# A change to a kernel

A Trainium2 kernel in Tile for eight cores. Each change is traced through the code before it is run; then its result is given, and at the end why.

## The inputs

From the reference program:

~~~python
kernel_name = 'mk_decoder_preln_d1_seqx_r8_2707fd'
~~~

The reference program's inputs, by name, type and shape, before any split over the cores:

~~~text
x: bfloat16 [16, 128, 256]
fside_S2_0: bfloat16 [128]
ctx_2048: bfloat16 [16, 128, 256]
L0_attn_W_Q: bfloat16 [16, 256, 128]
L0_attn_b_Q: bfloat16 [16, 128]
L0_attn_W_K: bfloat16 [16, 256, 128]
L0_attn_b_K: bfloat16 [16, 128]
L0_attn_W_V: bfloat16 [16, 256, 128]
L0_attn_b_V: bfloat16 [16, 128]
L0_attn_W_O: bfloat16 [16, 128, 256]
L0_attn_b_O: bfloat16 [256]
L0_xattn_k: bfloat16 [16, 256]
L0_ffn_gate_w: bfloat16 [16, 256]
L0_ffn_expert_gate_up: bfloat16 [16, 352, 256]
L0_ffn_expert_down: bfloat16 [16, 256, 176]
L0_ffn_shared_gate_up: bfloat16 [1408, 256]
L0_ffn_shared_down: bfloat16 [256, 704]
L0_ffn_shared_gate_vec: bfloat16 [1, 256]
~~~

## The kernel

This version passes the check below.

~~~python
from contextlib import ExitStack
import ml_dtypes
import numpy as np
import concourse.bass as bass
from concourse import mybir
BF = mybir.dt.bfloat16
F32 = mybir.dt.float32
ACT = mybir.ActivationFunctionType
ALU = mybir.AluOpType
AX = mybir.AxisListType
BFN = ml_dtypes.bfloat16
AXES = ("core_a", "core_b", "hbm")
EPS = 1e-5
GROUP = [list(range(8))]
def input_shard_spec():
    return {
        "x": (AXES, None, None),
        "ctx_2048": (AXES, None, None),
        "L0_ffn_expert_gate_up": (AXES, None, None),
        "L0_ffn_shared_gate_up": (AXES, None),
        "L0_ffn_expert_down": (None, AXES, None),
        "L0_ffn_shared_down": (AXES, None),
    }
def _tables():
    f = np.arange(64)
    inv = 1.0 / 10000.0 ** (2 * f / 128.0)
    ang = np.outer(inv, np.arange(128))
    s0 = 128.0 ** -0.25
    cos, sin = np.tile(np.cos(ang) * s0, (2, 2)), np.tile(np.sin(ang) * s0, (2, 2))
    rope = np.concatenate([cos, sin, -sin, cos], 1)
    ident = np.eye(128)
    q = np.arange(128) % 64
    mask_a = np.where(np.arange(64)[None, :] <= q[:, None], 0.0, -1e30)
    mask_b = np.where(np.arange(128)[None, :] <= 64 + q[:, None], 0.0, -1e30)
    bd = np.kron(np.eye(16), np.ones((8, 8)))
    z = np.zeros((128, 184))
    for b in range(2):
        for j in range(8):
            z[b * 64 + j * 8:b * 64 + j * 8 + 8, 56 + b * 64 + j] = 1.0
    const = np.concatenate([ident, mask_a, mask_b, bd, z, rope], 1)
    ex = np.kron(np.eye(16), np.ones((1, 8)))
    return const.astype(BFN), ex.astype(BFN)
def kernel(tc, ins, outs):
    nc = tc.nc
    out = outs[0]
    x, ctxi, fside = ins["x"], ins["ctx_2048"], ins["fside_S2_0"]
    WQ, WK, WV, WO = (ins["L0_attn_W_" + s] for s in "QKVO")
    bQ, bK, bV, bO = (ins["L0_attn_b_" + s] for s in "QKVO")
    kx = ins["L0_xattn_k"]
    gw, egu, edn = ins["L0_ffn_gate_w"], ins["L0_ffn_expert_gate_up"], ins["L0_ffn_expert_down"]
    sgu, sdn, svec = ins["L0_ffn_shared_gate_up"], ins["L0_ffn_shared_down"], ins["L0_ffn_shared_gate_vec"]
    const_np, ex_np = _tables()
    const_d = nc.inline_tensor(const_np, name="const_tab")
    exp_d = nc.inline_tensor(ex_np, name="exp_tab")
    kpad_d = nc.dram_tensor("kpad_d", [16, 384], BF)
    sy, pe, ve, sc, gp = nc.sync, nc.tensor, nc.vector, nc.scalar, nc.gpsimd
    with ExitStack() as es:
        P1 = es.enter_context(tc.tile_pool(name="p1", bufs=1))
        W = es.enter_context(tc.tile_pool(name="work", bufs=2))
        PS = es.enter_context(tc.tile_pool(name="ps", bufs=2, space=bass.MemoryType.PSUM))
        xnat = P1.tile([128, 2, 256], BF, name="xnat")
        sy.dma_start(out=xnat[:], in_=x[:, :, :].rearrange("b q c -> q b c"))
        NC = const_np.shape[1]
        const = P1.tile([128, 632], BF, name="const")
        sc.dma_start(out=const[:], in_=const_d[:, 0:632])
        ident = const[:, 0:128]
        mask_a = const[:, 128:192]
        mask_b = const[:, 192:320]
        bd = const[:, 320:448]
        zsel = const[:, 448:632]
        brow2 = P1.tile([8, 2, 256], BF, name="brow2")
        for i, bsrc in enumerate((bQ, bK)):
            sc.dma_start(out=brow2[:, i, :], in_=bsrc[:, :].rearrange("(a b) d -> a (b d)", b=2))
        kf = P1.tile([16, 256], BF, name="kf")
        sc.dma_start(out=kf[:], in_=kx[:, :])
        ropet = P1.tile([128, 1024], BF, name="ropet")
        sc.dma_start(out=ropet[:], in_=const_d[:, 632:1656])
        rope = ropet[:].rearrange("p (e c t) -> p e c t", e=2, c=2)
        kz = P1.tile([16, 384], BF, name="kz")
        gp.memset(kz[:], 0.0)
        gp.tensor_copy(out=kz[:, 0:256], in_=kf[:, 255::-1])
        gp.dma_start(out=kpad_d[:, :], in_=kz[:])
        wqk = [P1.tile([128, 2, 2, 4, 128], BF, name=f"wqk{g}", tag=f"wqk{g}") for g in range(4)]
        wq, wk = [w[:, 0] for w in wqk], [w[:, 1] for w in wqk]
        wv = [P1.tile([128, 4, 2, 128], BF, name=f"wv{g}") for g in range(4)]
        w1r = P1.tile([88, 8, 256], BF, name="w1r", tag="w1r")
        s1r = P1.tile([88, 2, 256], BF, name="s1r")
        def ldqk(dst, src, g):
            for k in range(2):
                sy.dma_start(out=dst[g][:, k],
                             in_=src[g * 4:(g + 1) * 4].rearrange("n (p k) d -> k p n d", k=2)[k])
        def ldv(g):
            sy.dma_start(out=wv[g][:].rearrange("p n k d -> p n (k d)"),
                         in_=WV[g * 4:(g + 1) * 4].rearrange("n (p k) d -> p n (k d)", k=2))
        for h in range(2):
            for g in (2 * h, 2 * h + 1):
                ldqk(wq, WQ, g)
                ldqk(wk, WK, g)
            if h == 0:
                brow = P1.tile([16, 128], BF, name="brow")
                sy.dma_start(out=brow[:], in_=bV[:, :])
            if h == 1:
                w2sh = P1.tile([32, 3520], BF, name="w2sh", tag="x1r")
                sy.dma_start(out=w2sh[:, 0:2816].rearrange("p (e i) -> p e i", e=16),
                             in_=edn[:, :, :].rearrange("e p i -> p e i"))
                sy.dma_start(out=w2sh[:, 2816:3520], in_=sdn[:, :])
                sy.dma_start(out=w1r[:], in_=egu[:, :, :].rearrange("e r c -> (e r) c").rearrange("(a p) c -> p a c", p=88))
                sy.dma_start(out=s1r[:], in_=sgu[:, :].rearrange("(a p) c -> p a c", p=88))
            ldv(2 * h)
            ldv(2 * h + 1)
        cx = P1.tile([128, 2, 256], BF, name="cx")
        xres = P1.tile([128, 2, 256], BF, name="xres")
        for dst, src in ((cx, ctxi), (xres, x)):
            for b in range(2):
                sy.dma_start(out=dst[b * 64:(b + 1) * 64], in_=src[b].rearrange("(t q) c -> q t c", t=2))
        fs = P1.tile([128, 2], BF, name="fs")
        for b in range(2):
            sy.dma_start(out=fs[b * 64:(b + 1) * 64, :], in_=fside[:].rearrange("(t q) -> q t", t=2))
        wo = P1.tile([128, 16, 256], BF, name="wo")
        for h in range(2):
            sy.dma_start(out=wo[:, h * 8:(h + 1) * 8], in_=WO[h * 8:(h + 1) * 8].rearrange("n d m -> d n m"))
        bo_r = P1.tile([1, 256], BF, name="bo_r")
        sy.dma_start(out=bo_r[:], in_=bO[:].unsqueeze(0))
        tt = P1.tile([128, 16, 256], BF, name="tt")
        kb = kpad_d[:, :]
        x1r = P1.tile([128, 16, 256], BF, name="x1r", tag="x1r")
        for h in range(2):
            sy.dma_start(out=tt[:, h * 8:(h + 1) * 8],
                         in_=bass.AP(tensor=kb.tensor, offset=kb.offset + h * 8 * 384, ap=[[1, 128], [384, 8], [1, 256]]))
        for b in range(2):
            for j in range(8):
                p0 = b * 64 + j * 8
                sy.dma_start(out=x1r[p0:p0 + 8, :, :], in_=ctxi[b].rearrange("(h i) l -> i h l", i=8))
        gr = P1.tile([17, 256], BF, name="gr")
        sy.dma_start(out=gr[0:16, :], in_=gw[:, :])
        sy.dma_start(out=gr[16:17, :], in_=svec[:, :])
        expm = P1.tile([16, 128], BF, name="expm")
        sy.dma_start(out=expm[:], in_=exp_d[:, :])
        ones = P1.tile([1, 256], BF, name="ones")
        ve.memset(ones[:], 1.0)
        mhalf = P1.tile([128, 1], F32, name="mhalf")
        gp.memset(mhalf[:], -0.5)
        def layernorm(src, dst):
            st = W.tile([128, 6], F32, tag="lnst", name="lnst")
            mv = W.tile([128, 2], F32, tag="lnmv", name="lnmv")
            ve.bn_stats(out=st[:], in_=src)
            ve.bn_aggr(out=mv[:], in_=st[:])
            r2 = W.tile([128, 1], F32, tag="lnr2", name="lnr2")
            ve.tensor_scalar(out=mv[:, 1:2], in0=mv[:, 1:2], scalar1=EPS, scalar2=None, op0=ALU.add)
            gp.tensor_tensor(out=r2[:], in0=mv[:, 1:2], in1=mhalf[:], op=ALU.pow)
            ve.tensor_scalar(out=dst, in0=src, scalar1=mv[:, 0:1], scalar2=r2[:, 0:1],
                             op0=ALU.subtract, op1=ALU.mult)
        def mtile(shape, tag="m", dt=F32):
            return PS.tile(shape, dt, tag=tag, name="ps_" + tag, bufs=1 if tag in ("tpa", "tph") else 2)
        bsb = P1.tile([128, 2, 2, 8], F32, name="bsb")
        ptb = mtile([128, 32], "tph", BF)
        for i in range(2):
            for eo in range(2):
                pe.transpose(ptb[:, (i * 2 + eo) * 8:(i * 2 + eo + 1) * 8], brow2[:, i, eo::2], ident[0:8, 0:8])
        ve.tensor_copy(out=bsb[:].rearrange("p a b c -> p (a b c)"), in_=ptb[:])
        xnT = P1.tile([128, 2, 2, 128], BF, name="xnT")
        for b in range(2):
            xn = W.tile([128, 256], BF, tag="xn")
            layernorm(xnat[:, b, :], xn[:])
            pt = mtile([128, 2, 128], "tph", BF)
            for k in range(2):
                pe.transpose(pt[:, k, :], xn[:, k::2], ident)
            ve.tensor_copy(out=xnT[:, :, b, :], in_=pt[:])
        qkr = P1.tile([128, 2, 8, 2, 256], BF, name="qkr")
        qr, kr = qkr[:, 0], qkr[:, 1]
        def proj_qk(pr):
            g, o = pr // 2, (pr % 2) * 2
            for i, wt in enumerate((wq, wk)):
                pq = mtile([128, 2, 256], "acc" if i else "m")
                for eo in range(2):
                    for k in range(2):
                        lw = wt[g][:, k].rearrange("p n d -> p (n d)")[:, o * 128 + eo:(o + 2) * 128:2]
                        pe.matmul(pq[:, eo, :], lhsT=lw, rhs=xnT[:, k].rearrange("p b q -> p (b q)"),
                                  start=(k == 0), stop=(k == 1))
                eo_s = W.tile([128, 2, 256], BF, tag="eo", bufs=3, name="eo")
                for eo in range(2):
                    sc.activation(out=eo_s[:, eo, :], in_=pq[:, eo, :], func=ACT.Identity,
                                  bias=bsb[:, i, eo, pr:pr + 1], scale=1.0)
                ab = W.tile([128, 2, 2, 256], BF, tag="ab", bufs=3, name="ab")
                ve.tensor_tensor(out=ab[:], in0=eo_s[:].unsqueeze(2).to_broadcast([128, 2, 2, 256]), in1=rope,
                                 op=ALU.mult)
                abf = ab[:].rearrange("p e c t -> p e (c t)")
                eng = gp if i == 1 else ve
                eng.tensor_tensor(out=qkr[:, i, pr].rearrange("p c t -> p (c t)"), in0=abf[:, 0], in1=abf[:, 1],
                                  op=ALU.add)
        vs = P1.tile([128, 2, 16, 128], BF, name="vs")
        def proj_v(g):
            for b in range(2):
                pv = mtile([128, 512], "acc" if b else "m")
                for k in range(2):
                    pe.matmul(pv[:], lhsT=xnT[:, k, b, :], rhs=wv[g][:, :, k, :], start=(k == 0), stop=(k == 1))
                (ve.tensor_copy if b else sc.copy)(out=vs[:, b, g * 4:(g + 1) * 4, :], in_=pv[:].rearrange("p (n d) -> p n d", n=4))
        mine_e = P1.tile([128, 4, 352], BF, name="mine_e")
        mine_s = P1.tile([128, 2, 176], BF, name="mine_s")
        w1e = P1.tile([128, 4, 8, 352], BF, name="w1e")
        w1s = P1.tile([128, 2, 1472], BF, name="w1s")
        mine_d = P1.tile([128, 28, 32], BF, name="mine_d")
        w2T = P1.tile([128, 8, 28, 32], BF, name="w2T")
        def shard_w():
            gp.memset(mine_d[64:128, 27, :], 0.0)
            ve.memset(w1s[:, :, 1408:1472], 0.0)
            for k in range(2):
                pt = mtile([128, 880], "tpa", BF)
                for e in range(2):
                    for gu in range(2):
                        for h in range(2):
                            c0 = gu * 352 + e * 176 + h * 88
                            pe.transpose(pt[:, c0:c0 + 88], w1r[:, e * 4 + gu * 2 + h, k * 128:(k + 1) * 128],
                                         ident[0:88, 0:88])
                for h in range(2):
                    pe.transpose(pt[:, 704 + h * 88:792 + h * 88], s1r[:, h, k * 128:(k + 1) * 128],
                                 ident[0:88, 0:88])
                ve.tensor_copy(out=mine_e[:, 2 * k:2 * k + 2, :], in_=pt[:, 0:704].rearrange("p (g f) -> p g f", g=2))
                ve.tensor_copy(out=mine_s[:, k, :], in_=pt[:, 704:880])
            pt = mtile([128, 28, 32], "tpa", BF)
            for j in range(28):
                n = 64 if j == 27 else 128
                src = w2sh[:, j:2816:22] if j < 22 else w2sh[:, 2816 + (j - 22) * 128:2816 + (j - 22) * 128 + n]
                pe.transpose(pt[0:n, j, :], src, ident[0:32, 0:32])
            ve.tensor_copy(out=mine_d[:, 0:27, :], in_=pt[:, 0:27, :])
            ve.tensor_copy(out=mine_d[0:64, 27, :], in_=pt[0:64, 27, :])
            w1s_v = w1s[:, :, 0:1408].rearrange("p k (r f) -> p k r f", r=8)
            with tc.collective(replica_groups=GROUP, shared_outs=[w1e[:], w1s[:], w2T[:]], sems=3) as cc:
                r0, r1, r2 = cc.sems
                i0 = cc.remote_dma_broadcast_einops(w1e[:], mine_e[:], remote_sem=r0, repeat="R p a f -> S p a R f")
                i1 = cc.remote_dma_broadcast_einops(w1s_v, mine_s[:], remote_sem=r1, repeat="R p a f -> S p a R f")
                i2 = cc.remote_dma_broadcast_einops(w2T[:], mine_d[:], remote_sem=r2, repeat="R p a f -> S p R a f")
                cc.wait_inc(r0, i0, acquire=[w1e[:]])
                cc.wait_inc(r1, i1, acquire=[w1s[:]])
                cc.wait_inc(r2, i2, acquire=[w2T[:]])
        zT = P1.tile([128, 2, 16, 128], BF, name="zT")
        def attn_group(t, par, prs):
            nh = len(prs)
            L = 64 * (t + 1)
            ps = mtile([128, nh, L], "s")
            mask = mask_a if t == 0 else mask_b
            pe.matmul(ps[:], lhsT=ident, rhs=mask.unsqueeze(1).to_broadcast([128, nh, L]), start=True, stop=False,
                      skip_group_check=True)
            sl = slice(par * 64, par * 64 + 64)
            for u, pr in enumerate(prs):
                for b in range(2):
                    for c in range(2):
                        q0 = b * 128 + t * 64
                        pe.matmul(ps[b * 64:(b + 1) * 64, u, :], lhsT=qr[sl, pr, c, q0:q0 + 64],
                                  rhs=kr[sl, pr, c, b * 128:b * 128 + L], start=False, stop=(c == 1),
                                  skip_group_check=True)
            nm = W.tile([128, 4], F32, tag="nm", name="nm")
            ve.tensor_reduce(out=nm[:], in_=ps[:], axis=AX.X, op=ALU.max, negate=True)
            p_s = W.tile([128, nh, L], BF, tag="p_s", name="p_s", bufs=2)
            rsum = W.tile([128, 4], F32, tag="rsum", name="rsum")
            for u in range(nh):
                sc.activation(out=p_s[:, u, :], in_=ps[:, u, :], func=ACT.Exp, bias=nm[:, u:u + 1], scale=1.0,
                              accum_out=rsum[:, u:u + 1])
            rinv = W.tile([128, 4], F32, tag="rinv", name="rinv")
            ve.reciprocal(out=rinv[:], in_=rsum[:])
            pn = W.tile([128, nh, L], BF, tag="pn", name="pn")
            gp.tensor_tensor(out=pn[:], in0=p_s[:], in1=rinv[:].unsqueeze(2).to_broadcast([128, nh, L]), op=ALU.mult)
            yield
            ptp = mtile([L, nh, 128], "tpa", BF)
            for u in range(nh):
                pe.transpose(ptp[:, u, :], pn[:, u, :], ident)
            pT = W.tile([128, 4, 128], BF, tag="pT", name="pT")
            ve.tensor_copy(out=pT[0:L], in_=ptp[:])
            pz = mtile([128, 4, 128], "s" if t else "m")
            for u in range(4):
                n = prs[u] * 2 + par
                for b in range(2):
                    bs = slice(b * 64, (b + 1) * 64)
                    pe.matmul(pz[:, u, bs], lhsT=vs[0:L, b, n, :], rhs=pT[0:L, u, bs], start=True, stop=True)
            n0 = prs[0] * 2 + par
            sc.copy(out=zT[:, t, n0:n0 + 7:2, :], in_=pz[:])
            yield
        skx = P1.tile([128, 2, 256], BF, name="skx")
        x2T = P1.tile([128, 2, 2, 128], BF, name="x2T")
        x2e = P1.tile([128, 2, 2, 128, 8], BF, name="x2e")
        def ctx_ops(t):
            if True:
                gp.tensor_scalar(out=skx[:, t, :], in0=cx[:, t, :], scalar1=fs[:, t:t + 1], scalar2=None, op0=ALU.mult)
                pt = mtile([128, 2, 128], "tph", BF)
                for mb in range(2):
                    pe.transpose(pt[:, mb, :], cx[:, t, mb * 128:(mb + 1) * 128], ident)
                for mb in range(2):
                    ve.tensor_copy(out=x2T[:, t, mb, :].rearrange("p (h b j) -> p b h j", h=8, b=2),
                                   in_=pt[:, mb].rearrange("p (b h j) -> p b h j", b=2, h=8))
                    gp.tensor_copy(out=x2e[:, t, mb], in_=x2T[:, t, mb, :].unsqueeze(2).to_broadcast([128, 128, 8]))
        bor = P1.tile([1, 256], BF, name="bor")
        bvT = P1.tile([128, 16], BF, name="bvT")
        def bor_ops():
            ptv = mtile([128, 16], "tph", BF)
            pe.transpose(ptv[:], brow[:], ident[0:16, 0:16])
            ve.tensor_copy(out=bvT[:], in_=ptv[:])
            pb = mtile([1, 256], "acc")
            for n in range(16):
                pe.matmul(pb[:], lhsT=bvT[:, n:n + 1], rhs=wo[:, n, :], start=(n == 0), stop=False)
            pe.matmul(pb[:], lhsT=ones[:, 0:1], rhs=bo_r[:], start=False, stop=True)
            ve.tensor_copy(out=bor[:], in_=pb[:])
        h1 = P1.tile([128, 2, 256], F32, name="h1")
        h2 = P1.tile([128, 2, 256], F32, name="h2")
        x3T = P1.tile([128, 2, 2, 128], BF, name="x3T")
        kv = P1.tile([128, 2, 16, 8, 8], BF, name="kv", tag="w1r")
        wmix = P1.tile([128, 2, 4, 128], BF, name="wmix")
        gT = P1.tile([128, 2, 17], BF, name="gT")
        vecb = P1.tile([128, 2, 128], BF, name="vecb")
        def gate_ops():
            pt = mtile([128, 2, 18], "tph", BF)
            for k in range(2):
                pe.transpose(pt[:, k, 0:17], gr[:, k * 128:(k + 1) * 128], ident[0:17, 0:17])
            ve.tensor_copy(out=gT[:], in_=pt[:, :, 0:17])
            ve.tensor_copy(out=vecb[:], in_=gT[:, :, 16:17].to_broadcast([128, 2, 128]))
        def hyena(t):
            po = mtile([128, 256], "acc")
            for i in range(16):
                n = (i // 8) * 8 + (i % 4) * 2 + (i // 4) % 2
                pe.matmul(po[:], lhsT=zT[:, t, n, :], rhs=wo[:, n, :], start=(i == 0), stop=False)
            pe.matmul(po[:], lhsT=ones[:, 0:128], rhs=bor[:], start=False, stop=True)
            ve.tensor_tensor(out=h1[:, t, :], in0=po[:], in1=xres[:, t, :], op=ALU.add)
            v = W.tile([128, 256], BF, tag="v", name="v")
            layernorm(h1[:, t, :], v[:])
            yield
            pt = mtile([128, 2, 128], "tph", BF)
            for mb in range(2):
                pe.transpose(pt[:, mb, :], v[:, mb * 128:(mb + 1) * 128], ident)
            vT = W.tile([128, 2, 128], BF, tag="vT", name="vT")
            for mb in range(2):
                sc.copy(out=vT[:, mb, :].rearrange("p (h b i) -> p b h i", h=8, b=2),
                        in_=pt[:, mb].rearrange("p (b h i) -> p b h i", b=2, h=8))
                ve.tensor_tensor(
                    out=kv[:, mb], in0=x2e[:, t, mb].rearrange("p (a j) i -> p a j i", j=8),
                    in1=vT[:, mb, :].rearrange("p (a i) -> p a i", i=8).unsqueeze(2).to_broadcast([128, 16, 8, 8]),
                    op=ALU.mult)
            sx = W.tile([128, 256], BF, tag="sx", name="sx")
            gp.tensor_tensor(out=sx[:], in0=v[:], in1=skx[:, t, :], op=ALU.mult)
            pd = mtile([128, 256], "tpa" if t else "m")
            pe.matmul(pd[:], lhsT=bd, rhs=sx[:], start=True, stop=True)
            skc = W.tile([128, 256], BF, tag="skc", name="skc")
            ve.tensor_tensor(out=skc[:], in0=pd[:], in1=cx[:, t, :], op=ALU.mult)
            yield
            pacc = mtile([128, 256], "acc")
            kvv = kv[:].rearrange("p m (h b) j i -> p m h (b j i)", b=2)
            for hh in range(4):
                py = mtile([128, 2, 256], ("acc" if hh % 2 else "tpa") if t else "m")
                for u in range(2):
                    h = hh * 2 + u
                    hg = t * 8 + h
                    pe.matmul(py[:, u, :], lhsT=kvv[:, 0, h, :], rhs=tt[:, hg, 255::-1], start=True, stop=False)
                    pe.matmul(py[:, u, 128:256], lhsT=kvv[:, 1, h, :], rhs=tt[:, hg, 255:127:-1], start=False,
                              stop=True)
                yx = W.tile([128, 2, 256], BF, tag="yx", name="yx")
                ve.tensor_tensor(out=yx[:], in0=py[:], in1=x1r[:, t * 8 + hh * 2:t * 8 + hh * 2 + 2, :], op=ALU.mult)
                for u in range(2):
                    h = hh * 2 + u
                    pe.matmul(pacc[:], lhsT=zsel[:, 56 - 8 * h:184 - 8 * h], rhs=yx[:, u, :], start=(h == 0),
                              stop=False)
                yield
            pe.matmul(pacc[:], lhsT=ident, rhs=skc[:], start=False, stop=True)
            ve.tensor_tensor(out=h2[:, t, :], in0=pacc[:], in1=h1[:, t, :], op=ALU.add)
            x3 = W.tile([128, 256], BF, tag="x3", name="x3")
            layernorm(h2[:, t, :], x3[:])
            pt = mtile([128, 2, 128], "tph", BF)
            for k in range(2):
                pe.transpose(pt[:, k, :], x3[:, k * 128:(k + 1) * 128], ident)
            ve.tensor_copy(out=x3T[:, t], in_=pt[:])
            yield
            pl = mtile([128, 16], "acc")
            for k in range(2):
                pe.matmul(pl[:], lhsT=x3T[:, t, k, :], rhs=gT[:, k, 0:16], start=(k == 0), stop=(k == 1))
            m8 = W.tile([128, 8], F32, tag="m8", name="m8")
            ve.max(out=m8[:], in_=pl[:])
            nh_ = W.tile([128, 1], F32, tag="nh", name="nh")
            ve.tensor_scalar(out=nh_[:], in0=m8[:, 0:1], scalar1=-0.5, scalar2=None, op0=ALU.mult)
            tx = W.tile([128, 16], F32, tag="tx", name="tx")
            sc.activation(out=tx[:], in_=pl[:], func=ACT.Tanh, bias=nh_[:, 0:1], scale=0.5)
            td = W.tile([128, 16], F32, tag="td", name="td")
            ve.tensor_scalar(out=td[:], in0=tx[:], scalar1=-1.0, scalar2=1.0, op0=ALU.mult, op1=ALU.add)
            ex = W.tile([128, 16], F32, tag="ex", name="ex")
            ve.reciprocal(out=td[:], in_=td[:])
            ve.scalar_tensor_tensor(out=ex[:], in0=tx[:], scalar=1.0, in1=td[:], op0=ALU.add, op1=ALU.mult)
            em = W.tile([128, 16], F32, tag="em", name="em")
            es_ = W.tile([128, 1], F32, tag="es", name="es")
            ve.scalar_tensor_tensor(out=em[:], in0=pl[:], scalar=m8[:, 3:4], in1=ex[:], op0=ALU.is_ge, op1=ALU.mult,
                                    accum_out=es_[:])
            cw = W.tile([128, 16], BF, tag="cw", name="cw")
            er = W.tile([128, 1], F32, tag="er", name="er")
            ve.reciprocal(out=er[:], in_=es_[:])
            ve.tensor_scalar(out=cw[:], in0=em[:], scalar1=er[:, 0:1], scalar2=None, op0=ALU.mult)
            ptc = mtile([16, 128], "tph", BF)
            pe.transpose(ptc[:], cw[:], ident)
            cwT = W.tile([16, 128], BF, tag="cwT", name="cwT")
            ve.tensor_copy(out=cwT[:], in_=ptc[:])
            pc = mtile([128, 2, 128], "acc")
            pe.matmul(pc[:, 0, :], lhsT=expm[:], rhs=cwT[:], start=True, stop=True)
            for k in range(2):
                pe.matmul(pc[:, 1, :], lhsT=vecb[:, k, :], rhs=x3T[:, t, k, :], start=(k == 0), stop=(k == 1))
            ve.tensor_copy(out=wmix[:, t, 0:2, :], in_=pc[:, 0:1, :].to_broadcast([128, 2, 128]))
            th = W.tile([128, 128], F32, tag="th", name="th")
            sc.activation(out=th[:], in_=pc[:, 1, :], func=ACT.Tanh, scale=0.5)
            ve.tensor_scalar(out=wmix[:, t, 2:4, :], in0=th[:].unsqueeze(1).to_broadcast([128, 2, 128]),
                             scalar1=0.5, scalar2=0.5, op0=ALU.mult, op1=ALU.add)
            yield
        def ffn(t):
            py2 = mtile([128, 256], "acc")
            yield
            for j0 in range(0, 28, 4):
                pgt = mtile([128, 4, 128], "m")
                put = mtile([128, 4, 128], "s")
                for gu, dstp in enumerate((pgt, put)):
                    for q in range(4):
                        j = j0 + q
                        for k in range(2):
                            if j < 22:
                                lw = w1e[:, 2 * k + gu].rearrange("p r f -> p (r f)")[:, j::22]
                            else:
                                c0 = gu * 704 + (j - 22) * 128
                                lw = w1s[:, k, c0:c0 + 128]
                            pe.matmul(dstp[:, q, :], lhsT=lw, rhs=x3T[:, t, k, :], start=(k == 0), stop=(k == 1))
                sg = W.tile([128, 4, 128], BF, tag="sg", name="sg")
                sc.activation(out=sg[:], in_=pgt[:], func=ACT.Silu)
                s2 = W.tile([128, 4, 128], BF, tag="s2", name="s2", bufs=3)
                ve.tensor_tensor(out=s2[:], in0=put[:], in1=sg[:], op=ALU.mult)
                if j0 < 20:
                    wb = wmix[:, t, 0:1, :].to_broadcast([128, 4, 128])
                elif j0 == 20:
                    wb = wmix[:, t]
                else:
                    wb = wmix[:, t, 2:3, :].to_broadcast([128, 4, 128])
                hT = W.tile([128, 4, 128], BF, tag="hT", name="hT", bufs=4)
                ve.tensor_tensor(out=hT[:], in0=s2[:], in1=wb, op=ALU.mult)
                for q in range(4):
                    j = j0 + q
                    pe.matmul(py2[:], lhsT=hT[:, q, :], rhs=w2T[:, :, j, :], start=(j == 0), stop=(j == 27))
                yield
            mine = P1.tile([128, 256], BF, name=f"mine{t}")
            every = P1.tile([128, 8, 256], BF, name=f"every{t}", tag=f"wqk{2 + t}")
            ve.tensor_tensor(out=mine[:], in0=py2[:], in1=h2[:, t, :], op=ALU.add)
            with tc.collective(replica_groups=GROUP, shared_outs=[every[:]], sems=1) as cc:
                (recv,) = cc.sems
                inc = cc.remote_dma_broadcast_einops(every[:], mine[:], remote_sem=recv, repeat="R p f -> S p R f")
                cc.wait_inc(recv, inc, acquire=[every[:]])
            for b in range(2):
                dst = out[:, t * 64:(t + 1) * 64, :].rearrange("(r b) q f -> b q r f", b=2)[b]
                sy.dma_start(out=dst, in_=every[b * 64:(b + 1) * 64, :, :])
            yield
        def step(g, n=1):
            for _ in range(n):
                next(g, None)
        at = {(t, i): attn_group(t, i % 2, [0, 1, 2, 3] if i < 2 else [4, 5, 6, 7]) for t in range(2) for i in range(4)}
        h0, h1_, f0, f1 = hyena(0), hyena(1), ffn(0), ffn(1)
        for pr in range(4):
            proj_qk(pr)
        proj_qk(4)
        proj_v(0)
        proj_qk(5)
        proj_v(1)
        proj_qk(6)
        step(at[0, 0])
        proj_qk(7)
        step(at[0, 1])
        proj_v(2)
        proj_v(3)
        step(at[0, 2])
        step(at[0, 0])
        step(at[0, 3])
        step(at[0, 1])
        ctx_ops(0)
        shard_w()
        step(at[0, 2])
        step(at[0, 3])
        bor_ops()
        gate_ops()
        step(at[1, 0])
        step(at[1, 1])
        step(h0, 3)
        step(at[1, 0])
        step(at[1, 2])
        step(at[1, 1])
        step(h0, 4)
        step(at[1, 3])
        step(at[1, 2])
        step(h0, 1)
        step(at[1, 3])
        ctx_ops(1)
        step(h0, 9)
        step(h1_, 7)
        step(f0, 4)
        step(h1_, 9)
        step(f0, 9)
        step(f1, 20)
~~~

## The check

Each version is built for the chip and then run in the instruction-level simulator with its race detector on. The run must end, and the outputs must be finite and agree with the reference within bounds. A version can fail by a data race, a semaphore race, a deadlock, NaN or inf, wrong values, a read of memory that it has not written, or a refusal by the build. The simulator fills memory that was never written with NaN and refuses most reads of bytes that still belong to an earlier tile. Tile gives a tile its slot at its first write; tiles of one tag take their slots in the order in which the code first writes them, while other ready work may be reordered; a deadlock over slots is found when the kernel is built.

## Change 1, to the kernel above

~~~diff
--- before.py
+++ after.py
@@ -76,10 +76,6 @@
         ropet = P1.tile([128, 1024], BF, name="ropet")
         sc.dma_start(out=ropet[:], in_=const_d[:, 632:1656])
         rope = ropet[:].rearrange("p (e c t) -> p e c t", e=2, c=2)
-        kz = P1.tile([16, 384], BF, name="kz")
-        gp.memset(kz[:], 0.0)
-        gp.tensor_copy(out=kz[:, 0:256], in_=kf[:, 255::-1])
-        gp.dma_start(out=kpad_d[:, :], in_=kz[:])
         wqk = [P1.tile([128, 2, 2, 4, 128], BF, name=f"wqk{g}", tag=f"wqk{g}") for g in range(4)]
         wq, wk = [w[:, 0] for w in wqk], [w[:, 1] for w in wqk]
         wv = [P1.tile([128, 4, 2, 128], BF, name=f"wv{g}") for g in range(4)]
@@ -92,22 +88,20 @@
         def ldv(g):
             sy.dma_start(out=wv[g][:].rearrange("p n k d -> p n (k d)"),
                          in_=WV[g * 4:(g + 1) * 4].rearrange("n (p k) d -> p n (k d)", k=2))
-        for h in range(2):
-            for g in (2 * h, 2 * h + 1):
-                ldqk(wq, WQ, g)
-                ldqk(wk, WK, g)
-            if h == 0:
-                brow = P1.tile([16, 128], BF, name="brow")
-                sy.dma_start(out=brow[:], in_=bV[:, :])
-            if h == 1:
-                w2sh = P1.tile([32, 3520], BF, name="w2sh", tag="x1r")
-                sy.dma_start(out=w2sh[:, 0:2816].rearrange("p (e i) -> p e i", e=16),
-                             in_=edn[:, :, :].rearrange("e p i -> p e i"))
-                sy.dma_start(out=w2sh[:, 2816:3520], in_=sdn[:, :])
-                sy.dma_start(out=w1r[:], in_=egu[:, :, :].rearrange("e r c -> (e r) c").rearrange("(a p) c -> p a c", p=88))
-                sy.dma_start(out=s1r[:], in_=sgu[:, :].rearrange("(a p) c -> p a c", p=88))
-            ldv(2 * h)
-            ldv(2 * h + 1)
+        for g in range(4):
+            ldqk(wq, WQ, g)
+            ldqk(wk, WK, g)
+        ldv(0)
+        ldv(1)
+        w2sh = P1.tile([32, 3520], BF, name="w2sh", tag="x2e")
+        sy.dma_start(out=w2sh[:, 0:2816].rearrange("p (e i) -> p e i", e=16), in_=edn[:, :, :].rearrange("e p i -> p e i"))
+        sy.dma_start(out=w2sh[:, 2816:3520], in_=sdn[:, :])
+        sy.dma_start(out=w1r[:], in_=egu[:, :, :].rearrange("e r c -> (e r) c").rearrange("(a p) c -> p a c", p=88))
+        sy.dma_start(out=s1r[:], in_=sgu[:, :].rearrange("(a p) c -> p a c", p=88))
+        brow = P1.tile([16, 128], BF, name="brow")
+        sy.dma_start(out=brow[:], in_=bV[:, :])
+        ldv(2)
+        ldv(3)
         cx = P1.tile([128, 2, 256], BF, name="cx")
         xres = P1.tile([128, 2, 256], BF, name="xres")
         for dst, src in ((cx, ctxi), (xres, x)):
@@ -123,7 +117,7 @@
         sy.dma_start(out=bo_r[:], in_=bO[:].unsqueeze(0))
         tt = P1.tile([128, 16, 256], BF, name="tt")
         kb = kpad_d[:, :]
-        x1r = P1.tile([128, 16, 256], BF, name="x1r", tag="x1r")
+        x1r = P1.tile([128, 16, 256], BF, name="x1r")
         for h in range(2):
             sy.dma_start(out=tt[:, h * 8:(h + 1) * 8],
                          in_=bass.AP(tensor=kb.tensor, offset=kb.offset + h * 8 * 384, ap=[[1, 128], [384, 8], [1, 256]]))
@@ -159,13 +153,27 @@
                 pe.transpose(ptb[:, (i * 2 + eo) * 8:(i * 2 + eo + 1) * 8], brow2[:, i, eo::2], ident[0:8, 0:8])
         ve.tensor_copy(out=bsb[:].rearrange("p a b c -> p (a b c)"), in_=ptb[:])
         xnT = P1.tile([128, 2, 2, 128], BF, name="xnT")
+        st0 = P1.tile([128, 2, 6], F32, name="st0")
+        mv0 = P1.tile([128, 2, 2], F32, name="mv0")
+        rs0 = P1.tile([128, 2], F32, name="rs0")
         for b in range(2):
-            xn = W.tile([128, 256], BF, tag="xn")
-            layernorm(xnat[:, b, :], xn[:])
-            pt = mtile([128, 2, 128], "tph", BF)
+            ve.bn_stats(out=st0[:, b, :], in_=xnat[:, b, :])
+        for b in range(2):
+            ve.bn_aggr(out=mv0[:, b, :], in_=st0[:, b, :])
+        ve.tensor_scalar(out=rs0[:], in0=mv0[:, :, 1], scalar1=EPS, scalar2=None, op0=ALU.add)
+        gp.tensor_tensor(out=rs0[:], in0=rs0[:], in1=mhalf[:].to_broadcast([128, 2]), op=ALU.pow)
+        for b in range(2):
+            xn = W.tile([128, 256], BF, tag="xn", name="xn")
+            ve.tensor_scalar(out=xn[:], in0=xnat[:, b, :], scalar1=mv0[:, b, 0:1], scalar2=rs0[:, b:b + 1],
+                             op0=ALU.subtract, op1=ALU.mult)
+            pt = mtile([128, 2, 128], "tpa" if b else "tph", BF)
             for k in range(2):
                 pe.transpose(pt[:, k, :], xn[:, k::2], ident)
             ve.tensor_copy(out=xnT[:, :, b, :], in_=pt[:])
+        kz = P1.tile([16, 384], BF, name="kz")
+        gp.memset(kz[:], 0.0)
+        gp.tensor_copy(out=kz[:, 0:256], in_=kf[:, 255::-1])
+        gp.dma_start(out=kpad_d[:, :], in_=kz[:])
         qkr = P1.tile([128, 2, 8, 2, 256], BF, name="qkr")
         qr, kr = qkr[:, 0], qkr[:, 1]
         def proj_qk(pr):
@@ -205,7 +213,7 @@
             gp.memset(mine_d[64:128, 27, :], 0.0)
             ve.memset(w1s[:, :, 1408:1472], 0.0)
             for k in range(2):
-                pt = mtile([128, 880], "tpa", BF)
+                pt = mtile([128, 880], "tph", BF)
                 for e in range(2):
                     for gu in range(2):
                         for h in range(2):
@@ -217,7 +225,7 @@
                                  ident[0:88, 0:88])
                 ve.tensor_copy(out=mine_e[:, 2 * k:2 * k + 2, :], in_=pt[:, 0:704].rearrange("p (g f) -> p g f", g=2))
                 ve.tensor_copy(out=mine_s[:, k, :], in_=pt[:, 704:880])
-            pt = mtile([128, 28, 32], "tpa", BF)
+            pt = mtile([128, 28, 32], "tph", BF)
             for j in range(28):
                 n = 64 if j == 27 else 128
                 src = w2sh[:, j:2816:22] if j < 22 else w2sh[:, 2816 + (j - 22) * 128:2816 + (j - 22) * 128 + n]
@@ -277,7 +285,7 @@
             yield
         skx = P1.tile([128, 2, 256], BF, name="skx")
         x2T = P1.tile([128, 2, 2, 128], BF, name="x2T")
-        x2e = P1.tile([128, 2, 2, 128, 8], BF, name="x2e")
+        x2e = P1.tile([128, 2, 2, 128, 8], BF, name="x2e", tag="x2e")
         def ctx_ops(t):
             if True:
                 gp.tensor_scalar(out=skx[:, t, :], in0=cx[:, t, :], scalar1=fs[:, t:t + 1], scalar2=None, op0=ALU.mult)
@@ -366,7 +374,7 @@
                 pe.transpose(pt[:, k, :], x3[:, k * 128:(k + 1) * 128], ident)
             ve.tensor_copy(out=x3T[:, t], in_=pt[:])
             yield
-            pl = mtile([128, 16], "acc")
+            pl = mtile([128, 16], "tpa")
             for k in range(2):
                 pe.matmul(pl[:], lhsT=x3T[:, t, k, :], rhs=gT[:, k, 0:16], start=(k == 0), stop=(k == 1))
             m8 = W.tile([128, 8], F32, tag="m8", name="m8")
@@ -392,7 +400,7 @@
             pe.transpose(ptc[:], cw[:], ident)
             cwT = W.tile([16, 128], BF, tag="cwT", name="cwT")
             ve.tensor_copy(out=cwT[:], in_=ptc[:])
-            pc = mtile([128, 2, 128], "acc")
+            pc = mtile([128, 2, 128], "tpa")
             pe.matmul(pc[:, 0, :], lhsT=expm[:], rhs=cwT[:], start=True, stop=True)
             for k in range(2):
                 pe.matmul(pc[:, 1, :], lhsT=vecb[:, k, :], rhs=x3T[:, t, k, :], start=(k == 0), stop=(k == 1))
@@ -450,30 +458,27 @@
                 next(g, None)
         at = {(t, i): attn_group(t, i % 2, [0, 1, 2, 3] if i < 2 else [4, 5, 6, 7]) for t in range(2) for i in range(4)}
         h0, h1_, f0, f1 = hyena(0), hyena(1), ffn(0), ffn(1)
-        for pr in range(4):
+        for pr in range(7):
             proj_qk(pr)
-        proj_qk(4)
-        proj_v(0)
-        proj_qk(5)
-        proj_v(1)
-        proj_qk(6)
         step(at[0, 0])
         proj_qk(7)
         step(at[0, 1])
-        proj_v(2)
-        proj_v(3)
+        proj_v(0)
+        proj_v(1)
         step(at[0, 2])
         step(at[0, 0])
         step(at[0, 3])
         step(at[0, 1])
-        ctx_ops(0)
+        proj_v(2)
+        proj_v(3)
         shard_w()
         step(at[0, 2])
         step(at[0, 3])
+        ctx_ops(0)
+        step(at[1, 0])
+        step(at[1, 1])
         bor_ops()
         gate_ops()
-        step(at[1, 0])
-        step(at[1, 1])
         step(h0, 3)
         step(at[1, 0])
         step(at[1, 2])
@@ -483,8 +488,8 @@
         step(at[1, 2])
         step(h0, 1)
         step(at[1, 3])
+        step(h0, 9)
         ctx_ops(1)
-        step(h0, 9)
         step(h1_, 7)
         step(f0, 4)
         step(h1_, 9)
~~~

### Trace

1. The hunks, in order.
- The `kz` block (memset, reversed copy, `gp.dma_start(out=kpad_d[:, :], in_=kz[:])`) leaves its early place.
- The weight loads are reordered. `w2sh` moves from tag `x1r` to tag `x2e`, and `brow` loads later.
- `x1r` gets its own default tag.
- The first layernorm is split into `st0`, `mv0`, `rs0`. The b=1 transpose uses PSUM tag `tpa`. The `kz` block reappears after this loop.
- The `shard_w` transposes move from `tpa` to `tph` (two shapes).
- `x2e` gets tag `x2e`.
- `pl` and `pc` move from `acc` to `tpa`.
- The emission order changes for `proj_qk`, `proj_v`, `ctx_ops`, `shard_w`, `bor_ops`, `gate_ops` and the attention steps.

2. SBUF space. The old slots were x1r/w2sh at 8192 B and x2e at 2·2·128·8·2 = 8192 B. The new ones are x1r at 8192 and x2e/w2sh at max(8192, 7040) = 8192. The new tiles add 48 + 16 + 8 B, at most about 128 B padded. Growth is negligible, so no sum is needed.

3. PSUM space. Tags `m`, `acc` and `s` have two banks each, and `tpa` and `tph` one each, making 8. The largest new `tph` tiles are 880·2 = 1760 B and 28·32·2 = 1792 B, both within 2048 B. `pc` is 1024 B. All fit.

4. The `kz` move: who writes `kpad_d`, and who reads it? The only writer is `gp.dma_start(out=kpad_d[:, :], in_=kz[:])`. The only reader is the `tt` load, two trips with `offset=kb.offset + h * 8 * 384` and `ap=[[1, 128], [384, 8], [1, 256]]`. For h=0 it starts at element 0 and reads rows 0 to 7, with a last column of 127 + 255 = 382. For h=1 it starts at 3072 and reads rows 8 to 15. Both lie inside [16, 384], so bounds are sound.

5. Their order in the changed code. The `tt` loop still stands directly before the `x1r` loads, ahead of `gr`, `expm`, `ones`, `mhalf`, `bsb` and the layernorm. The write now stands after `ve.tensor_copy(out=xnT[:, :, b, :], in_=pt[:])`. Could tracking put the write before the read? Dependencies are formed from the traced order: a read followed by a write gives a write-after-read edge, so the store waits for the two loads. Nothing makes a load wait for a later store. `kpad_d` is an internal `nc.dram_tensor`, not an input and not an inline table, and no other line fills it.

6. Could the loads run late enough by chance? An access edge through `kpad_d` holds the store behind both loads. If that edge were missing, the pair would be unordered, but the passing order needs exactly this tracking on the same tensor between a GpSimd DMA and a sync DMA. With the edge, both trips of the `tt` load take bytes never written. Every schedule has this.

7. Consequence downstream. `hyena` uses `rhs=tt[:, hg, 255::-1]` for hg 0 to 15, so every head multiplies by the unwritten contents, which the simulator fills with NaN. Even if the load itself were tolerated, `py`, `yx`, `pacc` and `h2` would be NaN. The finding stands at the `tt` load.

8. The `w2sh`/`x2e` slot. `w2sh` is first written by its DMA and last read by `pe.transpose(pt[0:n, j, :], src, ...)` at j=27 in `shard_w`. `x2e` is first written by `gp.tensor_copy(out=x2e[:, t, mb], ...)` in `ctx_ops(0)`. Was `ctx_ops(0)` before `shard_w`? It was, but the new order has `shard_w()`, two attention steps, then `ctx_ops(0)`. The release precedes the claim in program order, so there is no cycle.

9. The new layernorm. `st0[:, b, :]` is [128, 6] for b=0 and 1, and both are written before aggregation. `mv0[:, :, 1]` is [128, 2], matching `rs0`. The GpSimd pow has all operands in SBUF: `rs0`, and `mhalf` broadcast to [128, 2], with `mhalf` set earlier by `gp.memset`. The pow overwrites `rs0` elementwise. The scalars `mv0[:, b, 0:1]` and `rs0[:, b:b + 1]` are both F32, and two pointer scalars in one instruction must share a dtype according to the Trainium skill (DVE: scalar operands). Legal.

10. PSUM tag cycles. `pl` in `tpa` is last read by the `em` instruction, and `pc` is written only after `cwT`, which follows from `em`. The preceding t=1 `py` at hh=2 is read by `yx` earlier. For t=0 the preceding `tpa` users are attention transposes, each copied to `pT` in the same segment. `shard_w` has three `tph` tiles in turn, each followed at once by its copies. No wait turns back on itself.

11. Emission order of attention. `proj_qk(0..6)` precedes `step(at[0, 0])`, which needs pairs 0 to 3. The second half of `at[0, 0]` reads heads 0, 2, 4, 6, and `at[0, 1]` reads 1, 3, 5, 7; `proj_v(0)` and `proj_v(1)` wrote 0 to 7. The second halves of `at[0, 2]` and `at[0, 3]` read 8 to 15, after `proj_v(2)` and `proj_v(3)`. `at[0, 2]`'s first half needs pair 7, which `proj_qk(7)` has supplied. All present.

12. The third `pn`. With two slots, `at[0, 2]`'s `pn` waits for `at[0, 0]`'s transposes. Those need only the first `pn` and `tpa`, so the wait ends.

13. The later moves. `bor_ops` and `gate_ops` still precede `step(h0, 3)`, whose first segment reads `bor`. `brow` is loaded before `bor_ops`. `ctx_ops(1)` now follows `step(h0, 9)`, and `h0` reads only index t=0 of `skx` and `x2e`; it precedes `step(h1_, 7)`. `kv` reuses `w1r` after `shard_w`. Sound.

14. Weighing. The slot swap, layernorm split and retagging hold up. The moved `kz` block leaves both `tt` loads ahead of the sole write of `kpad_d`, on every schedule. The failure should be met as a read of DRAM never written. The rival naming is the NaN that this read brings in; a race is less likely, since the write is ordered behind the read.

Verdict before the run: it reads memory that it has not written, or goes out of bounds (chance of passing: 3 in 100).

### Result

The version produced NaN or inf.

~~~text
concourse.bass_interp.WorkerFailure: Worker process crashed during simulation: 1 (exit code 1), 2 (exit code 1), 3 (exit code 1), 4 (exit code 1), 5 (exit code 1), 6 (exit code 1), 7 (exit code 1), 8 (exit code 1)
Worker 1 raised bass_rust.NonfiniteError: kpad_d has 262144 nan elements, 100%
(The other workers' errors are in this exception's `raised`, and on stderr.)
~~~

## Trying a fix

Steps 5 and 6 found this fault. The `262144 nan elements, 100%` in `kpad_d` are one `tt` load of 128·8·256 elements. The repair keeps the `kz` block behind the pow and moves both `tt` loads behind its store.

~~~diff
--- before.py
+++ after.py
@@ -119,7 +119,4 @@
         kb = kpad_d[:, :]
         x1r = P1.tile([128, 16, 256], BF, name="x1r")
-        for h in range(2):
-            sy.dma_start(out=tt[:, h * 8:(h + 1) * 8],
-                         in_=bass.AP(tensor=kb.tensor, offset=kb.offset + h * 8 * 384, ap=[[1, 128], [384, 8], [1, 256]]))
         for b in range(2):
             for j in range(8):
@@ -175,4 +172,7 @@
         gp.tensor_copy(out=kz[:, 0:256], in_=kf[:, 255::-1])
         gp.dma_start(out=kpad_d[:, :], in_=kz[:])
+        for h in range(2):
+            sy.dma_start(out=tt[:, h * 8:(h + 1) * 8],
+                         in_=bass.AP(tensor=kb.tensor, offset=kb.offset + h * 8 * 384, ap=[[1, 128], [384, 8], [1, 256]]))
         qkr = P1.tile([128, 2, 8, 2, 256], BF, name="qkr")
         qr, kr = qkr[:, 0], qkr[:, 1]
~~~

The store of all 16·384 elements now precedes both loads, so each load waits for it and reads written data. `tt` has its own slot, is read only in `hyena`, and gains no bytes. The loads wait on `kf`, the GpSimd work and the store, which need no later tile. A second fault could lie in the swapped `w2sh`/`x2e` slot or the moved PSUM tags, but their claims follow the releases, so little risk remains. Chance of passing: 92 in 100.

The patched version passed the check.

The run confirms the cause: with both `tt` loads behind the `kpad_d` store, the check passes, and no second fault showed. It does not prove each retag, slot move or reordered step alone, and the patched version was not run on a chip. The patch cures the fault and adds only the order that the data needs. It gives up no part of the change; the two loads merely stand later in the code. No other load reads `kpad_d`.

## Why change 1 failed

The deciding rule is that Tile forms dependencies from access history in code order: a load traced before a store never waits for it. By the check's terms, memory that was never written is NaN. Before the change, the `kz` block stood ahead of the `tt` loads, so each load waited for the store.

On a chip the loads would take whatever the DRAM held before the store, and `tt` feeds every hyena matmul that forms `py`, so a run whose `kpad_d` did not already hold the table would give wrong values. That is harm in the code, not only an objection of the checker (not run).

The trace in hindsight. The verdict before the run had the cause right. Step 14 expected it "met as a read of DRAM never written"; the result is labelled NaN or inf, which the step named as the rival, though it was reported on the DRAM source and not on a later product.

Step 5 decided the case, with the sole writer found in step 4. Step 6 rightly kept the store behind both loads, and no race was reported. Recounted: the last column 382, the h=1 offset 3072, 1760 B and 1792 B in `tph`, and 48 + 16 + 8 B of new tiles all hold.

The patched version passed with the `w2sh` tag `x2e`, the layernorm split, the `tph` and `tpa` retags and the new emission order unchanged, so steps 8 to 13 met no objection from the check.

To carry over. When a block that fills an internal DRAM tensor moves down in a Tile kernel, find every load that needs the block's data and check that it still stands after the store, because a load traced first does not wait for a later write.
